# A change to a kernel

A Trainium2 kernel in raw Bass. Each change is traced through the code before it is run; then its result is given, and at the end why.

## The inputs

From the reference program:

~~~python
kernel_name = 'mk_gnn_resnorm_d1_gnn_r64_60270e'
_drawn_inputs = setup_inputs
def setup_inputs(seed: int=0):
    np.random.seed(seed)
    _w = jnp.asarray
    def _rec_inputs():
        import jax
        import jax.numpy as jnp
        _gk = jax.random.key(seed)
        x = -0.000202 + 1 * jax.random.normal(jax.random.fold_in(_gk, 1), (50000, 128), jnp.float32)
        src = jax.random.randint(jax.random.fold_in(_gk, 2), (12500,), 0, 50000, jnp.int32)
        dst = jnp.minimum((50000 * jax.random.uniform(jax.random.fold_in(_gk, 3), (12500,)) ** 2.0).astype(jnp.int32), 49999)
        _o = jnp.argsort(dst, stable=True)
        src = src[_o]
        dst = dst[_o]
        edge_attr_128 = -5.16925e-05 + 1.00005 * jax.random.normal(jax.random.fold_in(_gk, 11), (12500, 128), jnp.float32)
        return (x, src, dst, edge_attr_128)
    x, src, dst, edge_attr_128 = _rec_inputs()
    def _L0_gnn_setup():
        import jax, jax.numpy as jnp
        import numpy as np
        N_NODES = 50000
        N_EDGES = 12500
        X_DIM = 128
        HID = 128
        IN_CH = X_DIM + HID
        OUT_CH = 128
        key = jax.random.key(seed)
        ks = jax.random.split(key, 10)
        x = jax.random.normal(ks[0], (N_NODES, X_DIM), dtype=jnp.float32)
        edge_index = jax.random.randint(ks[1], (2, N_EDGES), 0, N_NODES, dtype=jnp.int64)
        edge_attr = jax.random.normal(ks[2], (N_EDGES, HID), dtype=jnp.float32)
        def lin(k, fan_in, fan_out):
            k1, k2 = jax.random.split(k)
            bound = 1.0 / np.sqrt(fan_in)
            W = jax.random.uniform(k1, (fan_in, fan_out), minval=-bound, maxval=bound, dtype=jnp.float32)
            b = jax.random.uniform(k2, (fan_out,), minval=-bound, maxval=bound, dtype=jnp.float32)
            return (W, b)
        W0, b0 = lin(ks[3], IN_CH, HID)
        W2, b2 = lin(ks[4], HID, HID)
        W3, b3 = lin(ks[5], HID, OUT_CH)
        return {'x': x, 'edge_index': edge_index, 'edge_attr': edge_attr, 'W0': W0, 'b0': b0, 'W2': W2, 'b2': b2, 'W3': W3, 'b3': b3}
    _L0_gnn_all = _L0_gnn_setup()
    _L0_gnn_in = {k: v for k, v in _L0_gnn_all.items() if k in ('W0', 'b0', 'W2', 'b2', 'W3', 'b3')}
    del _L0_gnn_all
    return {'x': x, 'src': src, 'dst': dst, 'edge_attr_128': edge_attr_128, 'L0_gnn_W0': _L0_gnn_in['W0'], 'L0_gnn_b0': _L0_gnn_in['b0'], 'L0_gnn_W2': _L0_gnn_in['W2'], 'L0_gnn_b2': _L0_gnn_in['b2'], 'L0_gnn_W3': _L0_gnn_in['W3'], 'L0_gnn_b3': _L0_gnn_in['b3']}
def setup_inputs(seed=0):
    import zlib
    import numpy as np
    out = dict(_drawn_inputs(seed))
    spreads = {}
    factors = {'L0_gnn_b0': 5.114}
    for name, (base, spread) in spreads.items():
        noise = np.random.default_rng([zlib.crc32(name.encode()), seed]).standard_normal(out[name].shape)
        drawn = base * np.exp(spread * noise) if base else spread * noise
        out[name] = jnp.asarray(drawn.astype(out[name].dtype))
    for name, factor in factors.items():
        out[name] = (out[name] * factor).astype(out[name].dtype)
    return out
~~~

## The kernel

This version passes the check below. Parts that the changes do not touch are left out, as marked.

~~~python
from contextlib import ExitStack
import concourse.bass as bass
from concourse import mybir
ALU = mybir.AluOpType
ACT = mybir.ActivationFunctionType
AX_X = mybir.AxisListType.X
F32 = mybir.dt.float32
BF16 = mybir.dt.bfloat16
I32 = mybir.dt.int32
P = 128
J = 4
EPS = 1e-5
SKIP = 65536.0
ID_BITS = 14
KEY_MASK = 65535
SIGN = 31
TOP = 2 ** 30
PAD = 2.0 ** 127
def gnn_resnorm(nc, x, src, attr, W0, b0, W2, b2, W3, b3, x_items, pairs, word_rows, key_rows, out):
    N, F = x.shape
    E = src.shape[0]
    EP = 125
    EC = E // EP
    assert F == P and E == EP * EC and EC % J == 0 and EC <= P
    assert N <= KEY_MASK and N < SKIP and E <= 2 ** ID_BITS and E < P * P
    ROWS = J * P
    COLS = J * EP
    ND = -(-N // ROWS)
    NE = EC // J
    WORD_ROWS = -(-E // P)
    ROW_BITS = 9
    assert ROWS == 1 << ROW_BITS
    SLOTS = 4
    SUM_SLOTS = 3
    AHEAD = 3
    Z = 3
    H = 3
    X = 7
    ROOT_SLOTS = 2
    DENSE_BETWEEN = 2
    ITEMS = [("dense", d) for d in range(ND - DENSE_BETWEEN * (NE - 1))]
# ... lines 42 to 45 left out
    LAST = len(ITEMS)
    ITEMS.append(("last", 0))
    NI = len(ITEMS)
    DENSE_AT = [c for c in range(NI) if ITEMS[c][0] == "dense"]
    EDGE_AT = [c for c in range(NI) if ITEMS[c][0] == "edge"]
    assert [ITEMS[c][1] for c in DENSE_AT] == list(range(ND)) and [ITEMS[c][1] for c in EDGE_AT] == list(range(NE))
    ALONE = 6
    ROOTS = [(c, c + 1) for c in range(0, NI - ALONE, 2)] + [(c,) for c in range(NI - ALONE, NI)]
    ROOT_OF = [r for r in range(len(ROOTS)) for c in ROOTS[r]]
    assert [c for items in ROOTS for c in items] == list(range(NI))
    LOG = 7
    def distances(k, low, high):
        return [1 << b for b in reversed(range(k)) if low <= b < high]
    first = sum(([("flip", k - 1, 0)] * (k > 1) + [("compare", k, d) for d in distances(k, 0, LOG)]
                 for k in range(1, LOG + 1)), [])
    GROUP = 4
    GROUPS = [first[n:n + GROUP] for n in range(0, len(first), GROUP)]
    TURNED = []
# ... lines 64 to 69 left out
    DONE = [1]
    for group in GROUPS:
        DONE.append(DONE[-1] + len(group))
    NET_AT = [1]
    for group in GROUPS:
        NET_AT.append((NET_AT[-1] + len(group)) % 2)
    OUT_STEP = [c + 7 if len(ROOTS[ROOT_OF[c]]) == 2 else c + 6 for c in range(NI)]
    SORT_AT = 1
    KEY_AT = SORT_AT + len(GROUPS)
    PAIR_X = {2 + 3 * g // 2: g for g in range(NE)}
    PAIR_ATTR = {2 + g: g for g in range(NE)}
    SUM_LEAD = 2
    SUM_AT = [EDGE_AT[g] - SUM_LEAD - (g == NE - 1) for g in range(NE)]
    SUMS = {SUM_AT[g]: g for g in range(NE)}
    END_AT = SUM_AT[-1] + 1
    STEPS_END = NI + 7
    FUSED_FROM = 8
    WARM_UP = 6
    PROMPT = min(d for d in range(ND) if OUT_STEP[DENSE_AT[d]] > DENSE_AT[ND - 1 - AHEAD])
    assert max(PAIR_X) + 4 < min(SUMS) and KEY_AT + 5 < min(SUMS)
    assert SUM_AT[-1] > EDGE_AT[-2] - 1 and END_AT + 2 == EDGE_AT[-1] and EDGE_AT[-1] + 1 == LAST
    with ExitStack() as ctx:
        def sb(name, shape, dt=F32):
            return ctx.enter_context(nc.sbuf_tensor(name, shape, dt))
        def psum(name):
            return ctx.enter_context(nc.psum_tensor(name, [P, J * P], F32))
        def sem(name):
            return ctx.enter_context(nc.semaphore(name))
        side_ps = psum("side_ps")
        l1_ps = [psum(f"l1_ps{k}") for k in range(2)]
        l2_ps = [psum(f"l2_ps{k}") for k in range(2)]
        z_ps = [psum(f"z_ps{k}") for k in range(Z)]
        w0x = sb("w0x", [P, P])
# ... lines 103 to 110 left out
        bias_x = sb("bias_x", [P, 1])
        bias1 = sb("bias1", [P, 1])
        neg_b0 = sb("neg_b0", [P, 1])
        b0_plus = sb("b0_plus", [P, 1])
        neg_bias1 = sb("neg_bias1", [P, 1])
# ... lines 116 to 119 left out
        bias_parts = sb("bias_parts", [P, 3])
        bias_rows = sb("bias_rows", [P, P], BF16)
# ... lines 122 to 127 left out
        ident = sb("ident", [P, P])
# ... lines 129 to 157 left out
        goes_on = sb("goes_on", [P, EC])
        stops = sb("stops", [P, EC])
        end_mask = sb("end_mask", [P, EC])
        keyB = sb("keyB", [P, SLOTS, COLS])
        same = sb("same", [P, 2 * J, EP])
        x_early = sb("x_early", [P, SLOTS, J, P])
        pair_edge = sb("pair_edge", [P, EC, 2 * P])
# ... lines 165 to 170 left out
        lastT = sb("lastT", [P, EC])
        last_sum = sb("last_sum", [P, P])
        end_sumT = sb("end_sumT", [P, EC])
        x_sb = sb("x_sb", [P, SLOTS, J * P])
        xT = sb("xT", [P, X, J * P])
        e1 = sb("e1", [P, 2, J * P])
        e2 = sb("e2", [P, 2, J * P])
# ... lines 178 to 194 left out
        setup_mm = sem("setup_mm")
        w3c_ready = sem("w3c_ready")
        bias2_ready = sem("bias2_ready")
        bias_x_ready = sem("bias_x_ready")
        parts_split = sem("parts_split")
        bias_rows_ready = sem("bias_rows_ready")
        neg_b0_ready = sem("neg_b0_ready")
        below_ready = sem("below_ready")
        net_done = sem("net_done")
        net_turned = sem("net_turned")
# ... lines 205 to 216 left out
        same_ready = sem("same_ready")
# ... lines 218 to 227 left out
        xT_ready = sem("xT_ready")
# ... lines 229 to 241 left out
        newton_step = sem("newton_step")
        rstd_ready = sem("rstd_ready")
        o_ready = sem("o_ready")
        keyB_loaded = [sem(f"keyB_loaded{k}") for k in range(SLOTS)]
        x_fetched = [sem(f"x_fetched{k}") for k in range(SLOTS)]
        x_paired = [sem(f"x_paired{k}") for k in range(SLOTS)]
        attr_paired = sem("attr_paired")
        pair_got = [sem(f"pair_got{k}") for k in range(SLOTS)]
        dense_out = sem("dense_out")
        x_loaded = [sem(f"x_loaded{k}") for k in range(SLOTS)]
        stored = [sem(f"stored{k}") for k in range(SLOTS)]
        scattered = sem("scattered")
        scatter_on = sem("scatter_on")
        def at_least(eng, semaphore, value):
            if value > 0:
                eng.wait_ge(semaphore, value)
        def got(g):
            return 16 * J * (g // SLOTS + 1)
        def is_dense(c):
            return ITEMS[c][0] == "dense"
        def item_in(c):
            return 0 <= c < NI
        def blocks(c):
            return 1 if c == LAST else J
        def rows(c):
            return P if is_dense(c) else EC if c == LAST else EP
        def cols(c):
            return blocks(c) * rows(c)
        def root_cols(r):
            return (P, 2 * J) if len(ROOTS[r]) == 2 else (rows(ROOTS[r][0]), blocks(ROOTS[r][0]))
        def root_at(c):
            return J * ROOTS[ROOT_OF[c]].index(c)
        def fused(s):
            return FUSED_FROM <= s < KEY_AT and s % 2 == 0
        def spared(s):
            return s < KEY_AT and not fused(s)
        def below_count(c):
            return sum(spared(n + 1) for n in range(c + 1))
        def run(parts, beside):
            beside = list(beside)
            for part in parts:
                part()
                if beside:
                    beside.pop(0)()
            for part in beside:
                part()
        block = ctx.enter_context(nc.Block())
        @block.sync
        def _(sp):
            sp.dma_start(src_i[0:EP, :], src.rearrange("(p c) -> p c", p=EP)).then_inc(src_loaded, 16)
            sp.dma_start(w0x[:], W0[0:P, :]).then_inc(w0x_loaded, 16)
            for k, b in enumerate((b0, b2, b3)):
                sp.dma_start(b_in[:, k:k + 1], b.rearrange("(p a) -> p a", a=1)).then_inc(b_loaded, 16)
            def rows_of(ap, d):
                first = N - ROWS if d == ND - 1 else d * ROWS
                return ap[first:first + ROWS, :].rearrange("(p j) f -> p (j f)", p=P)
            def load(d):
                if d >= SLOTS:
                    sp.wait_ge(xT_ready, d - SLOTS + 1)
                sp.dma_start(x_sb[:, d % SLOTS, :], x_items[d * P:(d + 1) * P, :]).then_inc(x_loaded[d % SLOTS], 16)
            def store(d):
                sp.wait_ge(o_ready, DENSE_AT[d] + 1)
                if d == ND - 1:
                    sp.wait_ge(stored[(d - 1) % SLOTS], 16 * ((d - 1) // SLOTS + 1))
                sp.dma_start(rows_of(out, d), o_sb[:, d % SLOTS, :]).then_inc(stored[d % SLOTS], 16)
            def confirm(d):
                sp.wait_ge(stored[d % SLOTS], 16 * (d // SLOTS + 1))
                sp.sem_inc(dense_out, 1)
                confirmed[0] = d
            confirmed = [-1]
            def pair_x(g):
                k = g % SLOTS
                sp.wait_ge(x_fetched[k], 16 * J * (g // SLOTS + 1))
                sp.dma_start(pairs.rearrange("(p c) f -> p c f", p=EP)[:, J * g:J * g + J, 0:P],
                             x_early[0:EP, k, :, :]).then_inc(x_paired[k], 16)
            def pair_attr(g):
                last = min(E, ROWS * (g + 1))
                sp.dma_start(pairs[ROWS * g:last, P:2 * P], attr[ROWS * g:last, :]).then_inc(attr_paired, 16)
            def load_keys(g):
                k = g % SLOTS
                at_least(sp, same_ready, J * (g - SLOTS + 1))
                sp.dma_start(keyB[:, k, :],
                             key_rows[g * COLS:g * COLS + COLS].rearrange("(a e) -> a e", a=1).to_broadcast([P, COLS]))\
                    .then_inc(keyB_loaded[k], 16)
            for c in range(1, AHEAD):
                load(c)
            sp.dma_start(w0e[:], W0[P:2 * P, :]).then_inc(w0e_loaded, 16)
            for c in range(STEPS_END):
                if c == KEY_AT:
                    sp.wait_ge(net_done, DONE[-1])
                    sp.dma_start(word_rows.rearrange("(c e) -> c e", e=P), net[0:WORD_ROWS, NET_AT[-1], :]).then_inc(words_stored, 16)
                    sp.wait_ge(words_stored, 16)
                    sp.dma_start(words[0:EC, :], word_rows[0:E].rearrange("(c e) -> c e", e=EP)).then_inc(words_loaded, 16)
                if item_in(c) and is_dense(c) and ITEMS[c][1] + AHEAD < ND:
                    load(ITEMS[c][1] + AHEAD)
# ... lines 337 to 345 left out
                    pair_attr(PAIR_ATTR[c])
                if c in PAIR_X:
                    pair_x(PAIR_X[c])
                if c == KEY_AT + 2:
                    sp.wait_ge(keyA_ready, 1)
                    sp.dma_start(key_rows.rearrange("(c e) -> c e", e=EP), keyA[0:EC, :]).then_inc(keys_stored, 16)
                if c == KEY_AT + 4:
                    sp.wait_ge(keys_stored, 16)
                    for g in range(SLOTS):
                        load_keys(g)
                if c in SUMS and SUMS[c] + SLOTS < NE:
                    load_keys(SUMS[c] + SLOTS)
        @block.gpsimd
        def _(pool):
            nc.gpsimd.iota(diff_i[:], pattern=[[1, P]], base=0, channel_multiplier=-1).then_inc(consts_made, 1)
# ... lines 361 to 365 left out
            def fetch_x(g):
                k = g % SLOTS
                at_least(pool, x_paired[k], 16 * (g // SLOTS))
                for j in range(J):
                    nc.gpsimd.indirect_dma_start(
                        out=x_early[0:EP, k, j, :], out_offset=None, in_=x[:, :],
                        in_offset=bass.IndirectOffsetOnAxis(ap=src_i[0:EP, J * g + j:J * g + j + 1], axis=0),
                    ).then_inc(x_fetched[k], 16)
            def gather(g):
                k = g % SLOTS
                if g >= SLOTS:
                    pool.wait_ge(pair_got[k], got(g - SLOTS))
                for c in range(J * g, J * g + J):
                    nc.gpsimd.indirect_dma_start(
                        out=pair_edge[0:EP, c, :], out_offset=None, in_=pairs[:, :],
                        in_offset=bass.IndirectOffsetOnAxis(ap=edge_i[0:EP, c:c + 1], axis=0),
                    ).then_inc(pair_got[k], 16)
            def may_scatter(c):
                need = pool.value_load(dense_need[0:1, c:c + 1], min_val=1, max_val=ND)
                pool.wait_ge(dense_out, need)
                pool.sem_inc(scatter_on, 1)
            def scatter_out(g):
                pool.wait_ge(o_ready, EDGE_AT[g] + 1)
                for c in range(J * g, J * g + J):
                    if g >= NE - 2:
                        may_scatter(c)
                    elif c == J * g:
                        may_scatter(J * g + J - 1)
                    nc.gpsimd.indirect_dma_start(
                        out=out[:, :], out_offset=bass.IndirectOffsetOnAxis(ap=target_i[0:EP, c:c + 1], axis=0),
                        in_=pair_edge[0:EP, c, 0:P], in_offset=None, bounds_check=N - 1, oob_is_err=False,
                    ).then_inc(scattered, 16)
# ... lines 398 to 400 left out
            for k in range(SLOTS):
                pool.wait_ge(x_paired[k], 16 * len(range(k, NE, SLOTS)))
            pool.wait_ge(attr_paired, 16 * NE)
            pool.wait_ge(edge_ready, 1)
            for g in range(NE):
# ... lines 406 to 422 left out
        def _(pe):
            T = nc.tensor
            def warm_up():
                pe.wait_ge(zeros_made, 1)
                for k in range(WARM_UP):
                    T.matmul(z_ps[2][:, 0:P], zeros[:], zeros[:], start=True, stop=True)
            def bias2_product():
                pe.wait_ge(w2_loaded, 16)
                T.matmul(z_ps[0][:, 0:1], w2[:], minus_one[:], start=True, stop=True).then_inc(setup_mm, 1)
            def bias_x_products():
                pe.wait_ge(b_loaded, 16 * 3)
                pe.wait_ge(w3c_ready, 1)
                T.matmul(z_ps[1][:, 0:1], center[:], b_in[:, 2:3], start=True, stop=False)
                T.matmul(z_ps[1][:, 0:1], w3c[:], minus_one[:], start=False, stop=True).then_inc(setup_mm, 1)
            def bias1_product():
                pe.wait_ge(bias_x_ready, 1)
                T.matmul(z_ps[2][:, 0:1], w0x[:], bias_x[:], start=True, stop=True)
            def turn_b0():
                pe.wait_ge(parts_split, 1)
                T.transpose(z_ps[2][0:3, P:2 * P], bias_parts[:], ident[:]).then_inc(setup_mm, 1)
            def turn_net(n):
                pe.wait_ge(net_done, DONE[TURNED[n]])
                T.transpose(side_ps[:, (n % 2) * P:(n % 2 + 1) * P], net[:, NET_AT[TURNED[n]], :], ident[:])\
                    .then_inc(net_turned, 1)
            def turn_words():
                pe.wait_ge(words_loaded, 16)
                T.transpose(side_ps[0:EP, P:P + EC], words[0:EC, :], ident[0:EC, 0:EC]).then_inc(words_turned, 1)
            def row_keys():
                pe.wait_ge(keyA_ready, 2)
                T.matmul(side_ps[0:EC, 3 * P:3 * P + 1], next_row[0:EC, 0:EC], end_next[0:EC, :], start=True, stop=True)
                pe.wait_ge(key_ready, 1)
                T.matmul(side_ps[:, 0:EC], first_row[0:EP, :], key[0:EP, :], start=True, stop=True)
                T.matmul(side_ps[:, P:P + EC], last_row[0:EP, :], key[0:EP, :], start=True, stop=True).then_inc(key_mm, 1)
            def turn_target():
                pe.wait_ge(target_known, 1)
                pe.wait_ge(ends_ready, 1)
                T.transpose(side_ps[0:EP, 2 * P:2 * P + EC], target[0:EC, :], ident[0:EC, 0:EC]).then_inc(target_turned, 1)
            def sums(g):
                def some(half):
                    def do():
                        if half == 0:
                            pe.wait_ge(pair_got[g % SLOTS], got(g))
                            at_least(pe, sum_ready, g)
                        for j in range(2 * half, 2 * half + 2):
                            c = J * g + j
                            pe.wait_ge(same_ready, c + 1)
                            T.matmul(side_ps[:, j * EP:(j + 1) * EP], pair_edge[0:EP, c, P:2 * P], same[0:EP, c % (2 * J), :],
                                     start=True, stop=True).then_inc(same_free, 1)
                    return do
                if g == 0:
                    pe.wait_ge(target_ready, 1)
                else:
                    pe.wait_ge(edge_xT_ready, g)
                return [some(0), some(1)]
            def turn_last():
                pe.wait_ge(last_ready, 1)
                T.transpose(side_ps[0:EC, 0:P], lastT[:], ident[:]).then_inc(last_turned, 1)
            def end_sums():
                pe.wait_ge(edge_xT_ready, NE)
                T.matmul(side_ps[:, P:P + EC], last_sum[0:EC, :], end_mask[0:EC, :], start=True, stop=True)\
                    .then_inc(end_sum_mm, 1)
            def add_bias(ps, n, done):
                T.matmul(ps, bias_rows[0:3, :], ones_row[0:3, 0:n], start=False, stop=True).then_inc(done, 1)
            def layer1(s, c):
                n = cols(c)
                d = ITEMS[c][1]
                if is_dense(c):
                    pe.wait_ge(x_loaded[d % SLOTS], 16 * (d // SLOTS + 1))
                    x_in = x_sb[:, d % SLOTS, :]
                else:
                    pe.wait_ge(edge_xT_ready, NE + 1 if c == LAST else d + 1)
                    x_in = xT[:, c % X, 0:n]
                at_least(pe, h1_ready, c - 1)
# ... lines 496 to 525 left out
            def layer2(c):
                n = cols(c)
                pe.wait_ge(h1_ready, c + 1)
                at_least(pe, h2_ready, c - 1)
                T.matmul(l2_ps[c % 2][:, 0:n], w2[:], h1[:, c % H, 0:n], start=True, stop=True).then_inc(l2_ready, 1)
            def layer3(c):
                q = rows(c)
                pe.wait_ge(h2_ready, c + 1)
                if is_dense(c):
                    pe.wait_ge(xT_ready, ITEMS[c][1] + 1)
                at_least(pe, o_ready, c - Z + 1)
                for j in range(blocks(c)):
                    z = z_ps[c % Z][0:q, j * P:(j + 1) * P]
                    T.matmul(z, xT[:, c % X, j * q:(j + 1) * q], center[:], start=True, stop=False)
                    mm = T.matmul(z, h2[:, c % H, j * q:(j + 1) * q], w3c[:], start=False, stop=True)
                mm.then_inc(z_ready, 1)
            warm_up()
            pe.wait_ge(w0x_loaded, 16)
            for c in range(STEPS_END):
                if c == 7:
                    pe.wait_ge(consts_made, 5)
                    pe.wait_ge(bias_rows_ready, 1)
                if c == EDGE_AT[0]:
                    pe.wait_ge(w0e_loaded, 16)
# ... lines 550 to 560 left out
                    beside = [bias2_product]
                elif c == 2:
                    beside = [bias_x_products, lambda: None, bias1_product]
                elif c == 5:
                    beside = [lambda: None, turn_b0]
                elif c - SORT_AT in TURNED:
                    beside = [lambda: None, lambda: turn_net(TURNED.index(c - SORT_AT))]
                elif c == KEY_AT + 1:
                    beside = [lambda: None, lambda: None, turn_words]
                elif c == KEY_AT + 2:
                    beside = [lambda: None, lambda: None, row_keys]
                elif c == KEY_AT + 4:
                    beside = [lambda: None, lambda: None, turn_target]
                elif c in SUMS:
                    beside = sums(SUMS[c])
                elif c == END_AT:
                    beside = [lambda: None, turn_last]
                elif c == EDGE_AT[-1] - 1:
                    beside = [lambda: None, lambda: None, lambda: None, end_sums]
                run(parts, beside)
        @block.scalar
        def _(act):
            A = nc.scalar
            def copy_sums(g):
                n = COLS
                act.wait_ge(same_free, J * (g + 1))
                at_least(act, l1_ready, EDGE_AT[g - SUM_SLOTS] + 1 if g >= SUM_SLOTS else 0)
                at_least(act, parts_ready, g - SUM_SLOTS + 1)
                A.copy(sumT[:, g % SUM_SLOTS, 0:n], side_ps[:, 0:n]).then_inc(sum_ready, 1)
            def turned(c):
                n = cols(c)
                if is_dense(c):
                    d = ITEMS[c][1]
                    act.wait_ge(x_loaded[d % SLOTS], 16 * (d // SLOTS + 1))
                    if c == 0:
                        act.wait_ge(bias_x_ready, 1)
                    turned_x = x_sb[:, d % SLOTS, :]
                else:
                    act.wait_ge(turn_ready, NE + 1 if c == LAST else ITEMS[c][1] + 1)
                    turned_x = side_ps[:, 0:n]
                A.activation(xT[:, c % X, 0:n], turned_x, ACT.Identity, bias=bias_x[:, 0:1])\
                    .then_inc(xT_ready if is_dense(c) else edge_xT_ready, 1)
            def exp(c, ps, ready, bias, e, done):
                n = cols(c)
                act.wait_ge(ready, c + 1)
                A.activation(e[:, c % 2, 0:n], ps[:, 0:n], ACT.Exp, bias=bias[:, 0:1]).then_inc(done, 1)
            def below(c, ps):
                act.wait_ge(l1_ready, c + 1)
                A.activation(e1[:, c % 2, :], ps[:, :], ACT.Relu, bias=neg_b0[:, 0:1], scale=-1.0).then_inc(below_ready, 1)
            def exp_below(c):
                act.wait_ge(below_ready, below_count(c))
                A.activation(e1[:, c % 2, :], e1[:, c % 2, :], ACT.Exp, scale=-1.0).then_inc(exp1_ready, 1)
            def squares(c):
# ... lines 614 to 624 left out
                if c == ROOTS[r][-1]:
# ... lines 626 to 630 left out
                    A.activation(y, y, ACT.Exp, scale=-0.5).then_inc(seed_ready, 1)
            act.dma_start(x_sb[:, 0, :], x_items[0:P, :]).then_inc(x_loaded[0], 16)
            act.dma_start(w2[:], W2[:, :]).then_inc(w2_loaded, 16)
            act.dma_start(w3[:], W3[:, :]).then_inc(w3_loaded, 16)
            A.preload_act_table_set("natural_log_exp_and_others")
            act.wait_ge(b_loaded, 16 * 3)
            for c in range(STEPS_END):
                if c == 2:
                    act.wait_ge(bias2_ready, 1)
                if c == 1:
                    act.wait_ge(neg_b0_ready, 1)
                if c == EDGE_AT[0] + 1:
                    act.wait_ge(bias_rows_ready, 1)
                parts = []
                if item_in(c - 1):
                    bias = bias1 if not is_dense(c - 1) else minus_one if fused(c) else b_in
# ... lines 647 to 665 left out
        def _(dve):
            chain = [0]
            def link(ins):
                chain[0] += 1
                ins.then_inc(dve_chain, 1)
                dve.wait_ge(dve_chain, chain[0])
            V = nc.vector
            def constants():
                V.memset(zeros[:], 0.0)
                V.memset(minus_one[:], -1.0).then_inc(zeros_made, 1)
                V.memset(eps[:], EPS)
                V.memset(ssq[:], 1.0)
                V.memset(net[:, 0, :], PAD)
                dve.wait_ge(consts_made, 2)
                V.tensor_copy(prow_f[:], prow_i[:])
                link(V.tensor_copy(diff[:], diff_i[:]))
                V.tensor_scalar(ident[:], diff[:], 0.0, None, ALU.is_equal)
                link(V.tensor_scalar(center[:], diff[:], 0.0, -1.0 / P, ALU.is_equal, ALU.add))
            def row_constants():
                V.memset(dup[:], 0.0)
                V.tensor_scalar(next_row[:], diff[:], 1.0, None, ALU.is_equal)
                V.tensor_scalar(first_row[:], zeros[:], prow_f[:, 0:1], 0.0, ALU.add, ALU.is_equal)
                V.tensor_scalar(last_row[:], zeros[:], prow_f[:, 0:1], float(EP - 1), ALU.add, ALU.is_equal)
            def center_w3():
                dve.wait_ge(w3_loaded, 16)
                link(V.reduce_sum(w3_sum[:], w3[:], AX_X))
                link(V.tensor_scalar(w3_mean[:], w3_sum[:], 1.0 / P, None, ALU.mult))
                V.tensor_scalar(w3c[:], w3[:], w3_mean[:, 0:1], None, ALU.subtract).then_inc(w3c_ready, 1)
            def make_bias2():
                dve.wait_ge(b_loaded, 16 * 3)
                V.tensor_scalar(neg_b0[:], b_in[:, 0:1], -1.0, None, ALU.mult).then_inc(neg_b0_ready, 1)
                V.tensor_scalar(b0_plus[:], b_in[:, 0:1], 1.0, None, ALU.add)
                dve.wait_ge(setup_mm, 1)
                link(V.tensor_scalar(bias2[:], z_ps[0][:, 0:1], b_in[:, 1:2], None, ALU.add))
                V.tensor_scalar(neg_bias2[:], bias2[:], -1.0, None, ALU.mult).then_inc(bias2_ready, 1)
            def make_bias_x():
                dve.wait_ge(setup_mm, 2)
                V.tensor_copy(bias_x[:], z_ps[1][:, 0:1]).then_inc(bias_x_ready, 1)
            def split_b0():
                link(V.tensor_scalar(bias_rest[:], b_in[:, 0:1], 1.0, None, ALU.add))
                for part in range(3):
                    link(V.tensor_copy(bias_low[:], bias_rest[:]))
                    if part < 2:
                        link(V.tensor_copy(bias_parts[:, part:part + 1], bias_low[:]))
                        link(V.tensor_tensor(bias_rest[:], bias_rest[:], bias_parts[:, part:part + 1], ALU.subtract))
                    else:
                        V.tensor_copy(bias_parts[:, part:part + 1], bias_low[:]).then_inc(parts_split, 1)
            def make_bias1():
                dve.wait_ge(setup_mm, 3)
                link(V.tensor_tensor(bias1[:], b_in[:, 0:1], z_ps[2][:, 0:1], ALU.subtract))
                V.tensor_scalar(neg_bias1[:], bias1[:], -1.0, None, ALU.mult)
                V.tensor_copy(bias_rows[0:3, :], z_ps[2][0:3, P:2 * P]).then_inc(bias_rows_ready, 1)
            def pack():
                dve.wait_ge(consts_made, 4)
                V.tensor_scalar(word_half[:], word_i[:], 1, None, ALU.logical_shift_right)
                V.tensor_scalar(flips[:, LOG, :], word_i[:], LOG - 1, SIGN, ALU.logical_shift_right, ALU.logical_shift_left)
                V.tensor_scalar(flips[:, LOG + 1, :], word_i[:], 1, SIGN, ALU.logical_shift_right, ALU.logical_shift_left)
                V.tensor_scalar(edge_id[0:EP, :], edge_id[0:EP, :], TOP, None, ALU.bitwise_or)
                dve.wait_ge(src_loaded, 16)
                link(V.tensor_scalar(src_high[0:EP, :], src_i[0:EP, :], ID_BITS, None, ALU.logical_shift_left))
                V.tensor_tensor(word_gray[:], word_i[:], word_half[:], ALU.bitwise_xor)
                link(V.tensor_tensor(net[0:EP, 0, 0:EC].bitcast(I32), src_high[0:EP, :], edge_id[0:EP, :],
                                     ALU.bitwise_or))
                V.tensor_tensor(net[:, 1, :].bitcast(I32), net[:, 0, :].bitcast(I32), flips[:, LOG + 1, :], ALU.bitwise_xor)\
                    .then_inc(net_done, 1)
                for k in range(LOG):
                    last = V.tensor_scalar(flips[:, k, :], word_gray[:], k, SIGN, ALU.logical_shift_right, ALU.logical_shift_left)
                link(last)
            def sort_group(n):
                half = [NET_AT[n]]
                done = [DONE[n]]
                def one(m):
                    op, k, d = GROUPS[n][m]
                    to = net[:, 1 - half[0], :]
                    if m == 0 and n in TURNED:
                        t = TURNED.index(n)
                        dve.wait_ge(net_turned, t + 1)
                        words = side_ps[:, (t % 2) * P:(t % 2 + 1) * P]
                    else:
                        dve.wait_ge(net_done, done[0])
                        words = net[:, half[0], :]
                    if op == "compare":
                        a, b = (words.rearrange("p (b h d) -> p b h d", h=2, d=d)[:, :, h, :] for h in range(2))
                        low, high = (to.rearrange("p (b h d) -> p b h d", h=2, d=d)[:, :, h, :] for h in range(2))
                        V.tensor_tensor(low, a, b, ALU.min)
                        V.tensor_tensor(high, a, b, ALU.max).then_inc(net_done, 1)
                        done[0] += 1
                    elif op == "flip":
                        mask = flips[:, k if k < LOG else LOG if k == 2 * LOG - 1 else k - LOG, :]
                        V.tensor_tensor(to.bitcast(I32), words.bitcast(I32), mask, ALU.bitwise_xor).then_inc(net_done, 1)
                        done[0] += 1
                    else:
                        V.tensor_copy(to, words).then_inc(net_done, 1)
                        done[0] += 1
                    half[0] = 1 - half[0]
                def some(first, last):
                    def do():
                        for m in range(first, min(last, len(GROUPS[n]))):
                            one(m)
                    return do
                return [some(0, 1), some(1, 2), some(2, 3), some(3, 5)]
# ... lines 767 to 779 left out
            def targets():
# ... lines 781 to 803 left out
                link(V.tensor_scalar(dense_need[0:1, :], dense_need[0:1, :], 1, ND, ALU.add, ALU.min))
                V.tensor_tensor(dense_need[0:1, :], dense_need[0:1, :], all_need[0:1, :], ALU.max).then_inc(ends_ready, 1)
            def keep_target():
                dve.wait_ge(target_turned, 1)
                V.tensor_copy(target_i[0:EP, :], side_ps[0:EP, 2 * P:2 * P + EC]).then_inc(target_ready, 1)
            def masks(g):
                def one(j):
                    def do():
                        c = J * g + j
                        if j == 0:
                            dve.wait_ge(keyB_loaded[g % SLOTS], 16 * (g // SLOTS + 1))
                        at_least(dve, same_free, c + 1 - 2 * J)
                        V.tensor_scalar(same[0:EP, c % (2 * J), :], keyB[0:EP, g % SLOTS, EP * j:EP * j + EP],
                                        key[0:EP, c:c + 1], None, ALU.is_equal).then_inc(same_ready, 1)
                    return do
                return [one(j) for j in range(J)]
            def keep_parts(g):
                dve.wait_ge(sum_ready, g + 1)
                spans = sumT[:, g % SUM_SLOTS, :].rearrange("p (j q) -> p j q", q=EP)
                V.tensor_copy(end_parts[:, J * g:J * g + J, :], spans[:, :, 0:EP:EP - 1]).then_inc(parts_ready, 1)
            def last_parts():
                dve.wait_ge(parts_ready, NE)
                V.tensor_copy(lastT[:, EC - 1:EC], end_parts[:, EC - 1:EC, 1])
                link(V.tensor_tensor(tails[:, 1:EC], end_parts[:, 1:EC, 0], goes_on[:, 1:EC], ALU.mult))
                V.tensor_tensor(lastT[:, 0:EC - 1], end_parts[:, 0:EC - 1, 1], tails[:, 1:EC], ALU.add).then_inc(last_ready, 1)
            def keep_last():
                dve.wait_ge(last_turned, 1)
                V.tensor_copy(last_sum[0:EC, :], side_ps[0:EC, 0:P]).then_inc(last_sum_ready, 1)
            def keep_end_sums():
                dve.wait_ge(end_sum_mm, 1)
                V.tensor_copy(end_sumT[:], side_ps[:, P:P + EC]).then_inc(end_sum_ready, 1)
            def elu_above(c, ps):
                dve.wait_ge(exp1_ready, c + 1)
                V.scalar_tensor_tensor(out=h1[:, c % H, :], in0=ps[:, :], scalar=b0_plus[:, 0:1], in1=e1[:, c % 2, :],
                                       op0=ALU.add, op1=ALU.max).then_inc(h1_ready, 1)
# ... lines 839 to 851 left out
            def root(r):
                q, n = root_cols(r)
                y, t = seed[0:q, r % ROOT_SLOTS, 0:n], newton[0:q, r % 2, 0:n]
                dve.wait_ge(seed_ready, r + 1)
                V.scalar_tensor_tensor(out=t, in0=y, scalar=-0.5, in1=y, op0=ALU.mult, op1=ALU.mult).then_inc(newton_step, 1)
                dve.wait_ge(newton_step, 2 * r + 1)
                V.scalar_tensor_tensor(out=t, in0=ssq[0:q, r % ROOT_SLOTS, 0:n], scalar=EPS, in1=t, op0=ALU.add, op1=ALU.mult)\
                    .then_inc(newton_step, 1)
                dve.wait_ge(newton_step, 2 * r + 2)
                V.scalar_tensor_tensor(out=rstd[0:q, r % 2, 0:n], in0=t, scalar=1.5, in1=y, op0=ALU.add, op1=ALU.mult)\
                    .then_inc(rstd_ready, 1)
# ... lines 863 to 883 left out
            for c in range(STEPS_END):
                def first_layer():
                    if item_in(c - 1):
                        bias, neg_bias = (b_in, neg_b0) if is_dense(c - 1) else (bias1, neg_bias1)
                        if spared(c):
                            elu_above(c - 1, l1_ps[(c - 1) % 2])
                        else:
                            elu(fused(c), c - 1, l1_ps[(c - 1) % 2], bias, neg_bias, e1, exp1_ready, min1_ready, h1, h1_ready)
                def second_layer():
                    if item_in(c - 3):
                        elu(False, c - 3, l2_ps[(c - 3) % 2], bias2, neg_bias2, e2, exp2_ready, min2_ready, h2, h2_ready)
                def scale():
                    if item_in(c - 6) and ROOTS[ROOT_OF[c - 6]][1:] == (c - 6,):
                        root(ROOT_OF[c - 6])
                def output():
                    for n in range(NI):
                        if OUT_STEP[n] == c:
                            if len(ROOTS[ROOT_OF[n]]) == 1:
                                root(ROOT_OF[n])
                            normalise(n)
                beside = []
                if SORT_AT <= c < KEY_AT:
                    beside = [lambda: None] * (c - SORT_AT in TURNED) + sort_group(c - SORT_AT)
                elif c == KEY_AT + 1:
                    beside = [lambda: None, lambda: None, lambda: None, sorted_keys]
                elif c == KEY_AT + 2:
                    beside = [lambda: None, lambda: None, lambda: None, targets]
                elif c == KEY_AT + 4:
                    beside = [lambda: None, lambda: None, lambda: None, keep_target]
                elif c + 1 in SUMS:
                    beside = masks(SUMS[c + 1])
# ... lines 915 to 918 left out
                parts = [scale, first_layer, output, second_layer]
                if c == 1:
                    parts = [scale, first_layer, make_bias_x, second_layer]
                elif c == 4:
                    parts = [scale, first_layer, split_b0, second_layer]
                elif c == 6:
                    parts = [scale, first_layer, make_bias1, second_layer]
                elif c == KEY_AT:
                    parts = [scale, first_layer, output, second_layer, row_constants]
# ... lines 928 to 930 left out
_INS = ['x', 'src', 'edge_attr_128', 'L0_gnn_W0', 'L0_gnn_b0', 'L0_gnn_W2', 'L0_gnn_b2', 'L0_gnn_W3', 'L0_gnn_b3']
def kernel(**inputs):
# ... lines 933 to 938 left out
    for name in _INS:
        a = _np.ascontiguousarray(inputs[name])
        arrays[f"in_{name}_dram"] = a
        args.append(nc.dram_tensor(f"in_{name}_dram", a.shape, _mybir.dt.from_np(a.dtype), kind="ExternalInput").ap())
    x_in = inputs['x']
# ... lines 944 to 946 left out
    x_items = nc.dram_tensor("x_items_dram", turned.shape, _mybir.dt.from_np(turned.dtype), kind="ExternalInput").ap()
    edges = inputs['src'].shape[0]
    pairs = nc.dram_tensor("pairs_dram", (edges, 2 * P), _mybir.dt.float32, kind="Internal").ap()
    word_rows = nc.dram_tensor("word_rows_dram", (-(-edges // P) * P,), _mybir.dt.float32, kind="Internal").ap()
    key_rows = nc.dram_tensor("key_rows_dram", (edges,), _mybir.dt.float32, kind="Internal").ap()
    out = nc.dram_tensor("out_0_dram", inputs['x'].shape, _mybir.dt.float32, kind="ExternalOutput").ap()
# ... lines 953 to 956 left out
~~~

## The check

Each version is built for the chip and then run in the instruction-level simulator with its race detector on. The run must end, and the outputs must be finite and agree with the reference within bounds. A version can fail by a data race, a semaphore race, a deadlock, NaN or inf, wrong values, a read of memory that it has not written, or a refusal by the build. The simulator fills memory that was never written with NaN and refuses most reads of bytes that still belong to an earlier tile.

## Change 1, to the kernel above

~~~diff
--- before.py
+++ after.py
@@ -32,6 +32,8 @@
     assert ROWS == 1 << ROW_BITS
     SLOTS = 4
     SUM_SLOTS = 3
+    X_SLOTS = 5
+    KEY_SLOTS = 3
     AHEAD = 3
     Z = 3
     H = 3
@@ -76,17 +78,17 @@
     OUT_STEP = [c + 7 if len(ROOTS[ROOT_OF[c]]) == 2 else c + 6 for c in range(NI)]
     SORT_AT = 1
     KEY_AT = SORT_AT + len(GROUPS)
-    PAIR_X = {2 + 3 * g // 2: g for g in range(NE)}
-    PAIR_ATTR = {2 + g: g for g in range(NE)}
+    PAIR_X = {3 + 13 * g // 8: g for g in range(NE)}
+    PAIR_ATTR = {2 + 13 * g // 8: g for g in range(NE)}
     SUM_LEAD = 2
     SUM_AT = [EDGE_AT[g] - SUM_LEAD - (g == NE - 1) for g in range(NE)]
     SUMS = {SUM_AT[g]: g for g in range(NE)}
     END_AT = SUM_AT[-1] + 1
     STEPS_END = NI + 7
-    FUSED_FROM = 8
+    FUSED_FROM = 10
     WARM_UP = 6
     PROMPT = min(d for d in range(ND) if OUT_STEP[DENSE_AT[d]] > DENSE_AT[ND - 1 - AHEAD])
-    assert max(PAIR_X) + 4 < min(SUMS) and KEY_AT + 5 < min(SUMS)
+    assert max(PAIR_X) + 4 < min(SUMS) and KEY_AT + 6 < min(SUMS)
     assert SUM_AT[-1] > EDGE_AT[-2] - 1 and END_AT + 2 == EDGE_AT[-1] and EDGE_AT[-1] + 1 == LAST
     with ExitStack() as ctx:
         def sb(name, shape, dt=F32):
@@ -158,7 +160,7 @@
         goes_on = sb("goes_on", [P, EC])
         stops = sb("stops", [P, EC])
         end_mask = sb("end_mask", [P, EC])
-        keyB = sb("keyB", [P, SLOTS, COLS])
+        keyB = sb("keyB", [P, KEY_SLOTS, COLS])
         same = sb("same", [P, 2 * J, EP])
         x_early = sb("x_early", [P, SLOTS, J, P])
         pair_edge = sb("pair_edge", [P, EC, 2 * P])
@@ -171,7 +173,7 @@
         lastT = sb("lastT", [P, EC])
         last_sum = sb("last_sum", [P, P])
         end_sumT = sb("end_sumT", [P, EC])
-        x_sb = sb("x_sb", [P, SLOTS, J * P])
+        x_sb = sb("x_sb", [P, X_SLOTS, J * P])
         xT = sb("xT", [P, X, J * P])
         e1 = sb("e1", [P, 2, J * P])
         e2 = sb("e2", [P, 2, J * P])
@@ -198,6 +200,7 @@
         bias_x_ready = sem("bias_x_ready")
         parts_split = sem("parts_split")
         bias_rows_ready = sem("bias_rows_ready")
+        bias1_ready = sem("bias1_ready")
         neg_b0_ready = sem("neg_b0_ready")
         below_ready = sem("below_ready")
         net_done = sem("net_done")
@@ -242,13 +245,13 @@
         newton_step = sem("newton_step")
         rstd_ready = sem("rstd_ready")
         o_ready = sem("o_ready")
-        keyB_loaded = [sem(f"keyB_loaded{k}") for k in range(SLOTS)]
+        keyB_loaded = [sem(f"keyB_loaded{k}") for k in range(KEY_SLOTS)]
         x_fetched = [sem(f"x_fetched{k}") for k in range(SLOTS)]
         x_paired = [sem(f"x_paired{k}") for k in range(SLOTS)]
         attr_paired = sem("attr_paired")
         pair_got = [sem(f"pair_got{k}") for k in range(SLOTS)]
         dense_out = sem("dense_out")
-        x_loaded = [sem(f"x_loaded{k}") for k in range(SLOTS)]
+        x_loaded = [sem(f"x_loaded{k}") for k in range(X_SLOTS)]
         stored = [sem(f"stored{k}") for k in range(SLOTS)]
         scattered = sem("scattered")
         scatter_on = sem("scatter_on")
@@ -296,9 +299,9 @@
                 first = N - ROWS if d == ND - 1 else d * ROWS
                 return ap[first:first + ROWS, :].rearrange("(p j) f -> p (j f)", p=P)
             def load(d):
-                if d >= SLOTS:
-                    sp.wait_ge(xT_ready, d - SLOTS + 1)
-                sp.dma_start(x_sb[:, d % SLOTS, :], x_items[d * P:(d + 1) * P, :]).then_inc(x_loaded[d % SLOTS], 16)
+                if d >= X_SLOTS:
+                    sp.wait_ge(xT_ready, d - X_SLOTS + 1)
+                sp.dma_start(x_sb[:, d % X_SLOTS, :], x_items[d * P:(d + 1) * P, :]).then_inc(x_loaded[d % X_SLOTS], 16)
             def store(d):
                 sp.wait_ge(o_ready, DENSE_AT[d] + 1)
                 if d == ND - 1:
@@ -318,8 +321,8 @@
                 last = min(E, ROWS * (g + 1))
                 sp.dma_start(pairs[ROWS * g:last, P:2 * P], attr[ROWS * g:last, :]).then_inc(attr_paired, 16)
             def load_keys(g):
-                k = g % SLOTS
-                at_least(sp, same_ready, J * (g - SLOTS + 1))
+                k = g % KEY_SLOTS
+                at_least(sp, same_ready, J * (g - KEY_SLOTS + 1))
                 sp.dma_start(keyB[:, k, :],
                              key_rows[g * COLS:g * COLS + COLS].rearrange("(a e) -> a e", a=1).to_broadcast([P, COLS]))\
                     .then_inc(keyB_loaded[k], 16)
@@ -330,6 +333,7 @@
                 if c == KEY_AT:
                     sp.wait_ge(net_done, DONE[-1])
                     sp.dma_start(word_rows.rearrange("(c e) -> c e", e=P), net[0:WORD_ROWS, NET_AT[-1], :]).then_inc(words_stored, 16)
+                if c == KEY_AT + 1:
                     sp.wait_ge(words_stored, 16)
                     sp.dma_start(words[0:EC, :], word_rows[0:E].rearrange("(c e) -> c e", e=EP)).then_inc(words_loaded, 16)
                 if item_in(c) and is_dense(c) and ITEMS[c][1] + AHEAD < ND:
@@ -346,15 +350,15 @@
                     pair_attr(PAIR_ATTR[c])
                 if c in PAIR_X:
                     pair_x(PAIR_X[c])
-                if c == KEY_AT + 2:
+                if c == KEY_AT + 3:
                     sp.wait_ge(keyA_ready, 1)
                     sp.dma_start(key_rows.rearrange("(c e) -> c e", e=EP), keyA[0:EC, :]).then_inc(keys_stored, 16)
-                if c == KEY_AT + 4:
+                if c == KEY_AT + 5:
                     sp.wait_ge(keys_stored, 16)
-                    for g in range(SLOTS):
+                    for g in range(KEY_SLOTS):
                         load_keys(g)
-                if c in SUMS and SUMS[c] + SLOTS < NE:
-                    load_keys(SUMS[c] + SLOTS)
+                if c in SUMS and SUMS[c] + KEY_SLOTS < NE:
+                    load_keys(SUMS[c] + KEY_SLOTS)
         @block.gpsimd
         def _(pool):
             nc.gpsimd.iota(diff_i[:], pattern=[[1, P]], base=0, channel_multiplier=-1).then_inc(consts_made, 1)
@@ -385,12 +389,12 @@
                 pool.wait_ge(dense_out, need)
                 pool.sem_inc(scatter_on, 1)
             def scatter_out(g):
+                singly = g >= NE - 2
+                may_scatter(J * g if singly else J * g + J - 1)
                 pool.wait_ge(o_ready, EDGE_AT[g] + 1)
                 for c in range(J * g, J * g + J):
-                    if g >= NE - 2:
+                    if singly and c > J * g:
                         may_scatter(c)
-                    elif c == J * g:
-                        may_scatter(J * g + J - 1)
                     nc.gpsimd.indirect_dma_start(
                         out=out[:, :], out_offset=bass.IndirectOffsetOnAxis(ap=target_i[0:EP, c:c + 1], axis=0),
                         in_=pair_edge[0:EP, c, 0:P], in_offset=None, bounds_check=N - 1, oob_is_err=False,
@@ -436,10 +440,10 @@
                 T.matmul(z_ps[1][:, 0:1], w3c[:], minus_one[:], start=False, stop=True).then_inc(setup_mm, 1)
             def bias1_product():
                 pe.wait_ge(bias_x_ready, 1)
-                T.matmul(z_ps[2][:, 0:1], w0x[:], bias_x[:], start=True, stop=True)
+                T.matmul(z_ps[2][:, 0:1], w0x[:], bias_x[:], start=True, stop=True).then_inc(setup_mm, 1)
             def turn_b0():
                 pe.wait_ge(parts_split, 1)
-                T.transpose(z_ps[2][0:3, P:2 * P], bias_parts[:], ident[:]).then_inc(setup_mm, 1)
+                T.transpose(side_ps[0:3, 3 * P:4 * P], bias_parts[:], ident[:]).then_inc(setup_mm, 1)
             def turn_net(n):
                 pe.wait_ge(net_done, DONE[TURNED[n]])
                 T.transpose(side_ps[:, (n % 2) * P:(n % 2 + 1) * P], net[:, NET_AT[TURNED[n]], :], ident[:])\
@@ -487,8 +491,8 @@
                 n = cols(c)
                 d = ITEMS[c][1]
                 if is_dense(c):
-                    pe.wait_ge(x_loaded[d % SLOTS], 16 * (d // SLOTS + 1))
-                    x_in = x_sb[:, d % SLOTS, :]
+                    pe.wait_ge(x_loaded[d % X_SLOTS], 16 * (d // X_SLOTS + 1))
+                    x_in = x_sb[:, d % X_SLOTS, :]
                 else:
                     pe.wait_ge(edge_xT_ready, NE + 1 if c == LAST else d + 1)
                     x_in = xT[:, c % X, 0:n]
@@ -543,6 +547,8 @@
             pe.wait_ge(w0x_loaded, 16)
             for c in range(STEPS_END):
                 if c == 7:
+                    pe.wait_ge(bias1_ready, 1)
+                if c == FUSED_FROM:
                     pe.wait_ge(consts_made, 5)
                     pe.wait_ge(bias_rows_ready, 1)
                 if c == EDGE_AT[0]:
@@ -561,15 +567,13 @@
                     beside = [bias2_product]
                 elif c == 2:
                     beside = [bias_x_products, lambda: None, bias1_product]
-                elif c == 5:
-                    beside = [lambda: None, turn_b0]
                 elif c - SORT_AT in TURNED:
                     beside = [lambda: None, lambda: turn_net(TURNED.index(c - SORT_AT))]
-                elif c == KEY_AT + 1:
+                elif c == KEY_AT + 2:
                     beside = [lambda: None, lambda: None, turn_words]
-                elif c == KEY_AT + 2:
+                elif c == KEY_AT + 3:
                     beside = [lambda: None, lambda: None, row_keys]
-                elif c == KEY_AT + 4:
+                elif c == KEY_AT + 5:
                     beside = [lambda: None, lambda: None, turn_target]
                 elif c in SUMS:
                     beside = sums(SUMS[c])
@@ -577,6 +581,8 @@
                     beside = [lambda: None, turn_last]
                 elif c == EDGE_AT[-1] - 1:
                     beside = [lambda: None, lambda: None, lambda: None, end_sums]
+                if c == 7:
+                    parts.append(turn_b0)
                 run(parts, beside)
         @block.scalar
         def _(act):
@@ -591,10 +597,10 @@
                 n = cols(c)
                 if is_dense(c):
                     d = ITEMS[c][1]
-                    act.wait_ge(x_loaded[d % SLOTS], 16 * (d // SLOTS + 1))
+                    act.wait_ge(x_loaded[d % X_SLOTS], 16 * (d // X_SLOTS + 1))
                     if c == 0:
                         act.wait_ge(bias_x_ready, 1)
-                    turned_x = x_sb[:, d % SLOTS, :]
+                    turned_x = x_sb[:, d % X_SLOTS, :]
                 else:
                     act.wait_ge(turn_ready, NE + 1 if c == LAST else ITEMS[c][1] + 1)
                     turned_x = side_ps[:, 0:n]
@@ -640,7 +646,7 @@
                 if c == 1:
                     act.wait_ge(neg_b0_ready, 1)
                 if c == EDGE_AT[0] + 1:
-                    act.wait_ge(bias_rows_ready, 1)
+                    act.wait_ge(bias1_ready, 1)
                 parts = []
                 if item_in(c - 1):
                     bias = bias1 if not is_dense(c - 1) else minus_one if fused(c) else b_in
@@ -713,8 +719,10 @@
             def make_bias1():
                 dve.wait_ge(setup_mm, 3)
                 link(V.tensor_tensor(bias1[:], b_in[:, 0:1], z_ps[2][:, 0:1], ALU.subtract))
-                V.tensor_scalar(neg_bias1[:], bias1[:], -1.0, None, ALU.mult)
-                V.tensor_copy(bias_rows[0:3, :], z_ps[2][0:3, P:2 * P]).then_inc(bias_rows_ready, 1)
+                V.tensor_scalar(neg_bias1[:], bias1[:], -1.0, None, ALU.mult).then_inc(bias1_ready, 1)
+            def keep_b0():
+                dve.wait_ge(setup_mm, 4)
+                V.tensor_copy(bias_rows[0:3, :], side_ps[0:3, 3 * P:4 * P]).then_inc(bias_rows_ready, 1)
             def pack():
                 dve.wait_ge(consts_made, 4)
                 V.tensor_scalar(word_half[:], word_i[:], 1, None, ALU.logical_shift_right)
@@ -811,9 +819,9 @@
                     def do():
                         c = J * g + j
                         if j == 0:
-                            dve.wait_ge(keyB_loaded[g % SLOTS], 16 * (g // SLOTS + 1))
+                            dve.wait_ge(keyB_loaded[g % KEY_SLOTS], 16 * (g // KEY_SLOTS + 1))
                         at_least(dve, same_free, c + 1 - 2 * J)
-                        V.tensor_scalar(same[0:EP, c % (2 * J), :], keyB[0:EP, g % SLOTS, EP * j:EP * j + EP],
+                        V.tensor_scalar(same[0:EP, c % (2 * J), :], keyB[0:EP, g % KEY_SLOTS, EP * j:EP * j + EP],
                                         key[0:EP, c:c + 1], None, ALU.is_equal).then_inc(same_ready, 1)
                     return do
                 return [one(j) for j in range(J)]
@@ -904,11 +912,11 @@
                 beside = []
                 if SORT_AT <= c < KEY_AT:
                     beside = [lambda: None] * (c - SORT_AT in TURNED) + sort_group(c - SORT_AT)
-                elif c == KEY_AT + 1:
+                elif c == KEY_AT + 2:
                     beside = [lambda: None, lambda: None, lambda: None, sorted_keys]
-                elif c == KEY_AT + 2:
+                elif c == KEY_AT + 3:
                     beside = [lambda: None, lambda: None, lambda: None, targets]
-                elif c == KEY_AT + 4:
+                elif c == KEY_AT + 5:
                     beside = [lambda: None, lambda: None, lambda: None, keep_target]
                 elif c + 1 in SUMS:
                     beside = masks(SUMS[c + 1])
@@ -919,9 +927,11 @@
                 parts = [scale, first_layer, output, second_layer]
                 if c == 1:
                     parts = [scale, first_layer, make_bias_x, second_layer]
+                elif c == 6:
+                    parts = [scale, first_layer, split_b0, second_layer]
+                elif c == 8:
+                    parts = [scale, first_layer, output, second_layer, keep_b0]
                 elif c == 4:
-                    parts = [scale, first_layer, split_b0, second_layer]
-                elif c == 6:
                     parts = [scale, first_layer, make_bias1, second_layer]
                 elif c == KEY_AT:
                     parts = [scale, first_layer, output, second_layer, row_constants]
~~~

### Trace

1. The hunks in order.
- Constants: `X_SLOTS = 5`, `KEY_SLOTS = 3`; new `PAIR_X`, `PAIR_ATTR`; `FUSED_FROM` 8 to 10; assert to `KEY_AT + 6`.
- `keyB` 4 to 3 slots, `x_sb` 4 to 5, with `keyB_loaded`, `x_loaded`; new semaphore `bias1_ready`.
- SP: `load`, `load_keys` modulus; words reload at KEY_AT+1; key store at +3; key loads at +5.
- Pool: `may_scatter` moves before the `o_ready` wait.
- PE: `bias1_product` increments `setup_mm`; `turn_b0` writes `side_ps[0:3, 384:512]` at step 7; waits split between step 7 and step `FUSED_FROM`; key steps one later.
- ACT: modulus, and `bias1_ready` at `EDGE_AT[0] + 1`.
- DVE: `make_bias1` at 4, `split_b0` at 6, new `keep_b0` at 8; key work one later.

2. Numbers. EC=100, ND=98, NE=25. The item asserts and `DENSE_BETWEEN` give EDGE_AT[g]=50+3g, so EDGE_AT[24]=122, LAST=123, NI=124. `SUM_AT` is 48, 51, ..., 117, 119. `PAIR_X` ends at 3+39=42, and 42+4<48 holds. 13g//8 rises at every g, so no dictionary key is lost. The full group list is partly left out; `first` has 34 entries, hence 9 groups, and no turned group is expected before group 9, which is step 10.

3. x slots. `load(5)` waits `xT_ready` 1, the turn of item 0, the previous owner of slot 0. Load 7 waits 3, for d=2; load 97 waits 93, for d=92. The relation "the owner has been turned" is the old one with modulus 5. `x_loaded[d % X_SLOTS]` reaches 16*(d//5+1) in SP, PE and ACT alike. ACT's DMA fills slot 0 and still increments `x_loaded[0]`. Where ACT calls `turned` relative to `exp` is left out, but its relation to the overwritten item has not changed. Closed.

4. Key slots. `load_keys(3)` at step 48 waits `same_ready` 4, the masks of group 0, which DVE makes at step 47. `load_keys(24)` at group 21's step waits 4*(24-3+1)=88, all masks through group 21, the owner of slot 0. The masks of group 24 wait `keyB_loaded[0]` 16*9; groups 0,3,...,24 are nine loads. Closed. The tensors' own bytes in SBUF grow by 2048-2000=48 per partition; the total cannot be formed.

5. Key chain. SP stores words at KEY_AT and reloads at +1 after `words_stored`; PE turns at +2, `sorted_keys` at +2, `row_keys` and `targets` at +3, `turn_target` and `keep_target` at +5. Each waits a semaphore raised in the same or an earlier step. `KEY_AT + 6 < min(SUMS)` keeps the elif for masks free. No cycle appears.

6. Bias 1. `setup_mm` now counts bias2=1, bias_x=2, bias1=3, b0 turn=4, all from in-order PE. `make_bias1` waits 3 at DVE step 4; PE step 2 supplies it after `bias_x_ready` from DVE step 1. Can layer 3 overwrite `z_ps[2]` early? Item 2 is its first user, and `layer3(2)` waits `h2_ready` 3, which DVE raises at step 5 after the linked read of `z_ps[2]` at step 4. Closed. Outputs dropped at DVE steps 4 and 6 do not exist, because the smallest `OUT_STEP` is 7.

7. The b0 rows. `split_b0` (DVE 6) raises `parts_split`; `turn_b0` (PE 7, last part) transposes [128,3] by `ident` into a [3,128] float32 region of the `side_ps` bank; `keep_b0` (DVE 8, last part) waits `setup_mm` 4. The Trainium skill's PSUM page says a bank shared by two engines at once in one quadrant collides, so `turn_net` must come later: it is at step 10 or after, behind the `bias_rows_ready` wait. Closed.

8. Who reads `bias_rows` first? `add_bias` reads `bias_rows[0:3, :]` and `ones_row`. The first fused step is `fused(10)`. ACT and DVE at step 10 take item c-1=9: ACT picks `minus_one if fused(c)` for it, so item 9's layer 1 must carry the bias. On which PE step is layer 1 of item 9 issued? The body of `layer1` and the list of parts are left out. The printed evidence: PE waits `w0e_loaded` at `c == EDGE_AT[0]`, while ACT waits `bias1_ready` at `EDGE_AT[0] + 1` for the same item; `assert ... SUM_AT[-1] > EDGE_AT[-2] - 1` places an edge's turn at EDGE_AT-1; ACT, DVE and Pool have no item for step 0. All suit layer 1 of item c on PE step c.

9. With that schedule item 9 is multiplied at PE step 9. The old code had `FUSED_FROM = 8`, first fused item 7, and the wait at `c == 7`, which is FUSED_FROM-1. The new wait is at `if c == FUSED_FROM:`, step 10, one step after the first `add_bias`. Step 7 now waits only `bias1_ready`, raised at DVE step 4.

10. Does something else order it? `layer1` of item 9 waits `h1_ready` 8, item 7, which DVE makes in `first_layer` of step 8. `keep_b0` is the fifth part of that same step, so it comes after. `layer2(7)` needs the same h1. `layer3(4)` needs h2 of item 4, from DVE step 7. None covers `keep_b0`. The write of `bias_rows` by DVE and the read by PE would have no order; the read may also find bytes not yet written. The `consts_made` 5 wait for `ones_row` moved late with it.

11. Scatter. `may_scatter` now does `value_load(dense_need...)` before `pool.wait_ge(o_ready, ...)`. Edge 0's `o_ready` implied `target_ready` through PE `sums(0)`, and so `ends_ready`. The printed Pool waits before it are `x_paired`, `attr_paired`, `edge_ready`, and `pair_got` in `gather`; whether the left-out Pool lines wait `ends_ready` or `target_ready` cannot be told. No deadlock: dense stores do not depend on the scatter in any printed line.

12. Weighing. Slots, key chain, `setup_mm` and PSUM banks close. The leading fault is the `bias_rows_ready` wait at step 10 against a first fused layer 1 that the printed schedule puts at step 9; `dense_need` read ahead of `o_ready` is a second possible fault of the same kind. Both could be reported as unordered accesses, or as a read of bytes not yet written. The uncertainty is the left-out PE schedule: if layer 1 of item c runs at step c+1, the wait is in time. The forecast is a data race, first on `bias_rows`.

Verdict before the run: it fails with a data race (chance of passing: 40 in 100).

### Result

The version passed the check.

## Why change 1 passed

A near version failed with a data race:

~~~text
PsumBankConflict: PSUM bank conflict (core 0): DVE READ(side_ps) and the earlier PE WRITE(side_ps) both use PSUM bank 0, partitions 0-31, and nothing orders them: the earlier instruction is PE instruction #81 and engine DVE is only synchronized with PE instructions through #70.
Prior Instruction I-2246 :  PE Matmult wait:S[net_done]>=37 out=[dt.float32@side_ps_set+128:[[512, 128], [1, 128]]] in=[dt.float32@ident_set:[[128, 128], [1, 128]], dt.float32@net_set+128:[[256, 128], [1, 128]]] start_tensor_calc=True stop_tensor_calc=True is_transpose=True tile_size=(128, 128) tile_position=(0, 0)  update:S[net_turned]++1
[cut]
~~~

From that version to this one:

~~~diff
--- before.py
+++ after.py
@@ -86,5 +86,5 @@
     END_AT = SUM_AT[-1] + 1
     STEPS_END = NI + 7
-    FUSED_FROM = 12
+    FUSED_FROM = 10
     WARM_UP = 6
     PROMPT = min(d for d in range(ND) if OUT_STEP[DENSE_AT[d]] > DENSE_AT[ND - 1 - AHEAD])
@@ -582,5 +582,5 @@
                 elif c == EDGE_AT[-1] - 1:
                     beside = [lambda: None, lambda: None, lambda: None, end_sums]
-                if c == 9:
+                if c == 7:
                     parts.append(turn_b0)
                 run(parts, beside)
@@ -930,5 +930,5 @@
                 elif c == 6:
                     parts = [scale, first_layer, split_b0, second_layer]
-                elif c == 10:
+                elif c == 8:
                     parts = [scale, first_layer, output, second_layer, keep_b0]
                 elif c == 4:
~~~

The easiest place to break is bank 0, which `side_ps` shares between the b0 rows and the sort's transposes. PE writes `side_ps[0:3, 3 * P:4 * P]` at the end of step 7, and DVE reads it in `keep_b0`, the last part of step 8. PE then stops at `if c == FUSED_FROM:`, step 10, on `pe.wait_ge(bias_rows_ready, 1)`, before `turn_net(0)` of that step. The read is therefore finished before any sort transpose touches the bank.

The near version had `FUSED_FROM = 12`, `turn_b0` at step 9 and `keep_b0` at step 10. There the wait came after `turn_net(1)` of step 11. That transpose needs only `net_done` 37. `DONE[9]` is 35 and the two operations of DVE's step 10 raise it to 37 ahead of `keep_b0`. The message names this pair: PE's `wait:S[net_done]>=37` write at column 128, and a DVE read of `side_ps`. DVE had already waited for `turn_net(0)`, but not for `turn_net(1)`.

The columns do not overlap. The deciding rule, in the message and the Trainium skill's PSUM page, is bank and quadrant, not address. That this pass holds on a chip was not run.

The trace in hindsight. Step 9 went wrong. It read the old `if c == 7:` as FUSED_FROM-1 and concluded that `add_bias` runs one step before the new wait. The wait at 7 had another likely purpose: old `bias_rows_ready` also marked that `z_ps[2]` had been read, and `layer3(2)` reuses that bank. The new `pe.wait_ge(bias1_ready, 1)` keeps that guard at step 7.

Step 8 placed layer 1 of item c on PE step c from `w0e_loaded` at `EDGE_AT[0]`, but a wait may stand a step early. `def layer1(s, c)` takes step and item separately, and ACT and DVE test `fused(c)` at the step that handles item c-1. That points to item 9 at step 10, likely behind the wait; the calls are not printed. The conclusion of step 10 and the forecast of step 12 rest on step 9 and fall with it, though step 12 itself names the case in which the wait is in time.

Step 11's suspected `dense_need` race was not reported for the passing version; the Pool lines that may order it are left out. Step 7 closed the real risk correctly.

To carry over. When a PSUM bank is shared with a later writer and a wait is tied to a step constant, check that the reader's completion wait stands before that writer's first issue, counting by bank. Do not take a wait's position as proof of when its consumer runs.
